# A change to a kernel

A Trainium2 kernel in raw Bass. Each change is traced through the code before it is run; then its result is given, and at the end why.

## The kernel

This version passes the check below. Parts that the changes do not touch are left out, as marked.

~~~python
import concourse.bass as bass
from concourse import mybir
from contextlib import ExitStack
def decoder_layer_program(nc, x, ctxT, wqT, wkT, wvT, woT, bv, bo, xqT, xkT, xvT,
                          w12, h1, h2, w3, columns, consts, outT):
    F32, F32R, BF16, I32 = mybir.dt.float32, mybir.dt.float32r, mybir.dt.bfloat16, mybir.dt.int32
    ALU, ACT, AX = mybir.AluOpType, mybir.ActivationFunctionType, mybir.AxisListType
    P = 128
    B, S, D = x.shape
    H, HD = 16, 16
    HID = w12.shape[1] * 128
    C = D // P
    GB = 4
    T = GB * S
    G = B // GB
    KH = HID // P
    LN_EPS, ATT_EPS, SCALE = 1e-5, 1e-6, HD ** -0.5
    NU = 4 * GB
    x2T_d = nc.dram_tensor("x2T_scratch", [D, B * S], F32, kind="Internal").ap()
    xnT_d = nc.dram_tensor("xn3T_scratch", [D, B * S], F32, kind="Internal").ap()
    parts_d = nc.dram_tensor("parts_scratch", [4, 3, D, T], BF16, kind="Internal").ap()
    def tokens(ap, g):
        v = ap.rearrange("(c p) t -> p c t", p=P)
        if isinstance(g, int):
            return v[:, :, g * T:(g + 1) * T]
        return v[:, :, bass.ds(g * T, T)]
    outer = ExitStack()
    def sem(name):
        return outer.enter_context(nc.semaphore(name))
    with outer:
        flag = outer.enter_context(nc.sbuf_tensor("inexact_flag", [1, 1], I32))
        flag_ready = sem("flag_ready")
        cols = outer.enter_context(nc.sbuf_tensor("columns_sb", [P, 4 * KH + 3 * C], F32))
        s1c, s2c, sh1c, sh2c = (cols[:, n * KH:(n + 1) * KH] for n in range(4))
        s3c, bqc, bkc = (cols[:, 4 * KH + n * C:4 * KH + (n + 1) * C] for n in range(3))
# ... lines 36 to 38 left out
        w12r = nc.alloc_sbuf_tensor_at("w12_r", [P, KH, 2, C, P], F32R, offset=base)
        h1r = nc.alloc_sbuf_tensor_at("h1_r", [P, KH, KH, P], F32R, offset=base + KH * 2 * C * P * 4)
        w_loaded = {n: sem(f"{n}_loaded") for n in ("w12a", "w12b", "h1a", "h1b", "h2", "w3")}
        EARLY = ((w12r[:, 0:half], w12[:, 0:half], "w12a"), (w12r[:, half:KH], w12[:, half:KH], "w12b"),
                 (h1r[:, 0:half], h1[:, 0:half], "h1a"))
        ctx = ExitStack()
        with ctx:
            def sb(name, shape, dt=F32):
                return ctx.enter_context(nc.sbuf_tensor(name, shape, dt))
            Q_PARTS, K_PARTS = (0, 1, 2, 0, 1, 0), (0, 0, 0, 1, 1, 2)
            KR = HD * len(Q_PARTS)
            qs, ks = sb("qs", [KR, H, T], BF16), sb("ks", [KR, H, T], BF16)
# ... lines 51 to 63 left out
            xn1T = sb("xn1T", [P, C, T])
# ... lines 65 to 67 left out
            xn2T = sb("xn2T", [P, C, T])
            x2 = sb("x2", [P, GB, D])
            xn3 = sb("xn3", [P, GB, D])
            x2T = sb("x2T", [P, C, T])
            xn3T = sb("xn3T", [P, C, T])
            ctxs = sb("ctxs", [P, C, T])
# ... lines 74 to 77 left out
            ex = sb("ex", [P, 2, T])
            qf = sb("qf", [P, C, T])
            kf = sb("kf", [P, C, T])
            qp = sb("qp", [P, 3, C, T], BF16)
            kp = sb("kp", [P, 3, C, T], BF16)
            xqs, xks = sb("xqs", [KR + 2, H, T], BF16), sb("xks", [KR + 2, H, T], BF16)
# ... lines 84 to 100 left out
            bank = [ctx.enter_context(nc.psum_tensor(f"bank{n}", [P, 512], F32)) for n in range(8)]
            NP = 3
            pb, lin_bank, sbk, ob = bank[0:NP], bank[3], bank[4:6], bank[6:8]
# ... lines 104 to 133 left out
            streams = {"start": "Q", "fill": "LQ", "first": "LQX", "mid": "TLQX", "drain": "TLX", "last": "TX", "end": "T"}
# ... lines 135 to 148 left out
            for b in range(GB):
                at = 4 * b
                plan += [("L", "lin_sums_out", b, dict(scalar=at + 5.6)),
# ... lines 152 to 159 left out
                         ("T", "ln3", b, dict(vector=.8)) if b == 3 else ("X", "ln3", b, dict(vector=at + 18.5)),
                         ("T", "x2T", b, dict(tensor=1.6 + .7 * b, scalar=1.8 + .7 * b, sync=1.9 + .7 * b))]
# ... lines 162 to 247 left out
            def _(eng):
                x_v = x.rearrange("(g b) s d -> g s b d", b=GB)
                def load_x(g):
                    src = x_v[g] if isinstance(g, int) else x_v[bass.ds(g, 1)].rearrange("g s b d -> (g s) b d")
                    eng.dma_start(x_in[:, :, :], src).then_inc(x_loaded, 16)
                def load_bits(g):
                    wait_count(eng, wbits_read, NB * g)
                    at = 0
                    for w in (w12.rearrange("p m z k o -> p m (z k o)"), h1.rearrange("p m k o -> p m (k o)"),
# ... lines 257 to 259 left out
                        src = w[:, g, :] if isinstance(g, int) else w[:, bass.ds(g, 1), :].rearrange("p m n -> p (m n)")
                        eng.dma_start(wbits[:, at:at + n], src.bitcast(I32)).then_inc(wbits_loaded, 16)
# ... lines 262 to 265 left out
                for dst, src in ((wq, wqT), (wk, wkT), (wv, wvT), (wo, woT), (xwq, xqT), (xwk, xkT), (xwv, xvT)):
                    eng.dma_start(dst[:, :, :], src.rearrange("(c p) o -> p c o", p=P)).then_inc(weights, 16)
# ... lines 268 to 284 left out
                def body(kind, i):
                    for step, n in steps(kind, "sync"):
# ... lines 287 to 291 left out
                        elif step == "x2T" and n % C == C - 1:
                            eng.wait_ge(x2T_done, 2 * C * (i - 1) + n + 1)
                            dst, src = ((x2T_d, x2T), (xnT_d, xn3T))[n // C]
                            eng.dma_start(tokens(dst, i - 1), src[:, :, :]).then_inc(stored, 16)
# ... lines 296 to 318 left out
            def _(eng):
# ... lines 320 to 325 left out
                def ln_rstd(ln, n, g, b):
                    eng.wait_ge(ln["mean_var"], GB * g + b + 1)
                    eng.tensor_tensor(ve[:, n, b:b + 1], mv[:, n, b, 1:2], eps[:, 0:1], ALU.add).then_inc(ln["ve"], 1)
# ... lines 329 to 331 left out
                def masked(g, n):
                    eng.wait_ge(lin_c, NU * g + n + 1)
                    slot = att[:, 0, n % NA, :, :]
                    eng.tensor_tensor(slot, slot, causal.rearrange("p (o s) -> p o s", o=1).broadcast_to([P, 4, S]), ALU.mult)\
                       .then_inc(lin_a, 1)
                def residual_bias(g):
# ... lines 338 to 341 left out
                    eng.tensor_tensor(xb[:, :, :], x_in[:, :, :],
                                      bob[:, :].rearrange("p (o d) -> p o d", o=1).broadcast_to([P, GB, D]),
                                      ALU.add).then_inc(xb_done, 1)
                def third(name, g, rest, parts):
                    _, rested, part2, part3, stored_, _ = PART[name]
                    eng.wait_ge(part2, g + 1)
                    eng.tensor_tensor(parts[:, 2, :, :], rest[:, :, :], parts[:, 1, :, :], ALU.subtract).then_inc(part3, 1)
                def body(kind, i):
                    for step, n in steps(kind, "gpsimd"):
                        if kind == "last" and (step, n) == ("x_divide", 2):
# ... lines 352 to 354 left out
                            for dst, src, s in EARLY:
                                eng.dma_start(dst, src).then_inc(w_loaded[s], 16)
# ... lines 357 to 376 left out
            def _(eng):
                eng.wait_ge(weights, NW)
                eng.preload_act_table(ACT.Exp)
                eng.activation(identb[:, :], ident, ACT.Copy).then_inc(act_const, 1)
                def turned(kind, c, g, ln, name, dst, last_use, per):
# ... lines 382 to 384 left out
                    eng.activation(dst[:, c, :], pbank(kind, f"{name}{c}")[:, :], ACT.Copy).then_inc(ln["xnT"], 1)
# ... lines 386 to 391 left out
                def scores_out(g, n):
                    eng.wait_ge(lin_s, NU * g + n + 1)
                    wait_count(eng, av_done[0], NU * g + n - NA + 1)
                    eng.activation(att[:, 0, n % NA, :, :], lin_bank[:, :].rearrange("p (j s) -> p j s", j=4), ACT.Copy)\
# ... lines 396 to 400 left out
                def first_part(name, g, src, parts):
# ... lines 402 to 404 left out
                    eng.activation(parts[:, 0, :, :], src[:, :, :], ACT.Copy).then_inc(part1, 1)
                def first_part_psum(kind, name, g, ready, parts, c):
# ... lines 407 to 409 left out
                    eng.activation(parts[:, 0, c, :], pbank(kind, f"{name}{c}")[:, :], ACT.Copy).then_inc(PART[name][0], 1)
                def second_part(name, g, rest, parts):
                    _, rested, part2, _, _, _ = PART[name]
                    eng.wait_ge(rested, (g + 1) * (C if name[0] == "x" else 1))
                    eng.activation(parts[:, 1, :, :], rest[:, :, :], ACT.Copy).then_inc(part2, 1)
                def sums_out(g, part, b):
                    eng.wait_ge(av_done[part], NU * g + 4 * b + 4)
                    wait_count(eng, turned_sums[part], GB * g + b)
                    eng.activation(sums[:, part, :, :], ob[part][:, :].rearrange("p (u s) -> p u s", u=4), ACT.Copy)\
                       .then_inc(sums_done[part], 1)
                def oT_out(kind, i, b):
# ... lines 421 to 423 left out
                    eng.activation(oT[:, b % 2, :, :], pbank(kind, f"on{b}")[:, 0:D].rearrange("p (c s) -> p c s", c=C),
                                   ACT.Copy).then_inc(oT_done, 1)
                def xv_out(kind, g, n):
# ... lines 427 to 431 left out
                    eng.activation(xv[:, 2 * n:2 * n + 2, :, 0:HD].rearrange("p b h d -> p (b h) d"),
                                   pbank(kind, f"xv{n}")[:, :].rearrange("p (h d) -> p h d", d=HD), ACT.Copy)\
                       .then_inc(xv_done, 1)
                def shift_out(kind, i, b):
                    eng.wait_ge(sh_psum, GB * i + b + 1)
                    wait_count(eng, sh_rows[b % 2], 32 * (2 * i + b // 2))
                    eng.activation(shiftT[:, b % 2, :],
                                   pbank(kind, f"sh{b}")[0:32, 0:S // 2].bitcast(BF16), ACT.Copy)\
# ... lines 440 to 444 left out
                def exponentials(i, n):
                    eng.wait_ge(x_s, NU * i + n + 1)
                    wait_count(eng, av_done[1], NU * i + n - NA + 1)
                    eng.activation(att[:, 1, n % NA, :, :],
                                   sbank("x_scores", n)[:, :].rearrange("p (j s) -> p j s", j=4), ACT.Exp, scale=SCALE)\
                       .then_inc(x_e, 1)
                def body(kind, i):
                    for step, n in steps(kind, "scalar"):
# ... lines 453 to 482 left out
                        elif step == "keep_x1":
# ... lines 484 to 486 left out
                            eng.activation(x2[:, :, :], x1[:, :, :], ACT.Copy).then_inc(kept, 1)
# ... lines 488 to 493 left out
                        elif step == "x2T":
# ... lines 495 to 497 left out
                            eng.activation((x2T, xn3T)[n // C][:, n % C, :], pbank(kind, f"x2T{n}")[:, :], ACT.Copy)\
# ... lines 499 to 501 left out
            def _(eng):
                eng.memset(xks[KR:KR + 2, :, :], 1.0).then_inc(const_ready, 1)
                eng.wait_ge(weights, NW)
                eng.tensor_scalar(bq1[:, :], bqc[:, :], 1.0, None, ALU.add).then_inc(bias_ready, 1)
                eng.tensor_scalar(bk1[:, :], bkc[:, :], 1.0, None, ALU.add).then_inc(bias_ready, 1)
                eng.wait_ge(bias_ready, 2)
                def mean_var(ln, n, src, g, b):
                    eng.bn_stats(stats[:, n, b, :], src[:, b, :]).then_inc(ln["stats"], 1)
# ... lines 510 to 512 left out
                def normalise(ln, n, dst, src, g, b, per, last):
# ... lines 514 to 516 left out
                    eng.tensor_scalar(dst[:, b, :], src[:, b, :], mv[:, n, b, 0:1], rstd[:, n, b:b + 1],
                                      ALU.subtract, ALU.mult).then_inc(ln["xn"], 1)
# ... lines 519 to 522 left out
                def qk_out(kind, g, t, c):
# ... lines 524 to 529 left out
                    eng.scalar_tensor_tensor((qf if t == "q" else kf)[:, c, :], pbank(kind, f"{t}{c}")[:, :],
                                             (bq1 if t == "q" else bk1)[:, c:c + 1], ex[:, c, :],
                                             ALU.add, ALU.max).then_inc(qk_done, 1)
                def rest(name, g, src, parts):
                    part1, rested, _, _, _, _ = PART[name]
                    eng.wait_ge(part1, g + 1)
                    eng.tensor_tensor(src[:, :, :], src[:, :, :], parts[:, 0, :, :], ALU.subtract).then_inc(rested, 1)
                def rest_psum(kind, name, g, dst, parts, c):
# ... lines 538 to 541 left out
                    eng.tensor_tensor(dst[:, c, :], pbank(kind, f"{name}{c}")[:, :], parts[:, 0, c, :], ALU.subtract)\
                       .then_inc(rested, 1)
                def v_out(kind, g, n):
# ... lines 545 to 549 left out
                    for b in range(2):
                        last = eng.tensor_tensor(v[:, 2 * n + b, :, 0:HD], heads(pbank(kind, f"v{n}"), b * H, H, HD),
                                                 heads(bvb, 0, H, HD), ALU.add)
                    last.then_inc(v_done, 1)
                def divide(kind, use, g, part, b):
# ... lines 555 to 557 left out
                    eng.tensor_scalar(denom[:, part, :], bank_[:, :, HD], (ATT_EPS, 0.0)[part], None, ALU.add)\
# ... lines 559 to 564 left out
                    eng.tensor_tensor(heads(o[:, part, :], 0, H, HD), bank_[:, :, 0:HD],
                                      rec[:, part, :].rearrange("p (h o) -> p h o", o=1).broadcast_to([P, H, HD]),
                                      ALU.mult).then_inc(divided[part], 1)
                def residual1(kind, g, b):
# ... lines 569 to 572 left out
                    eng.tensor_tensor(x1[:, b, :], pbank(kind, f"wo{b}")[:, 0:D], xb[:, b, :], ALU.add)\
# ... lines 574 to 581 left out
                def shift(i, b):
# ... lines 583 to 585 left out
                    eng.tensor_scalar(nshift[:, b % 2, 0, :], mx[:, b % 2, :], -1.0, None, ALU.mult).then_inc(sh_hi, 1)
                    eng.wait_ge(sh_hi, GB * i + b + 1)
                    eng.scalar_tensor_tensor(nshift[:, b % 2, 1, :], mx[:, b % 2, :], -1.0, nshift[:, b % 2, 0, :],
                                             ALU.mult, ALU.subtract).then_inc(sh_lo, 1)
                def residual2(kind, g, b):
# ... lines 591 to 594 left out
                    eng.tensor_tensor(x2[:, b, :], x2[:, b, :], o[:, 1, :], ALU.add).then_inc(x2_done, 1)
# ... lines 596 to 649 left out
            def _(eng):
# ... lines 651 to 653 left out
                def turn(kind, i, g, src, name, ready, done, n, c):
                    eng.wait_ge(ready, GB * g + GB)
                    wait_pbank(eng, kind, i, f"{name}{n}")
                    for b in range(GB):
                        mm = eng.transpose(pbank(kind, f"{name}{n}")[:, b * S:(b + 1) * S], src[:, b, c * P:(c + 1) * P], ident)
                    mm.then_inc(done, 1)
                def project(kind, i, name, w, src, done, m):
                    wait_pbank(eng, kind, i, f"{name}{m}")
                    for c in range(C):
                        mm = eng.matmul(pbank(kind, f"{name}{m}")[:, :], w[:, c, m * P:(m + 1) * P], src[:, c, :],
                                        start=(c == 0), stop=(c == C - 1))
                    mm.then_inc(done, 1)
                def values(kind, i, name, w, src, done, n):
                    wait_pbank(eng, kind, i, f"{name}{n}")
                    for b in (2 * n, 2 * n + 1):
                        for c in range(C):
                            mm = eng.matmul(pbank(kind, f"{name}{n}")[:, b % 2 * D:b % 2 * D + D],
                                            src[:, c, b * S:(b + 1) * S], w[:, c, :],
                                            start=(c == 0), stop=(c == C - 1))
                    mm.then_inc(done, 1)
                def lin_scores(i, n):
# ... lines 675 to 679 left out
                    for j in range(4):
                        mm = eng.matmul(lin_bank[:, j * S:(j + 1) * S], ks[:, h + j, b * S:(b + 1) * S],
                                        qs[:, h + j, b * S:(b + 1) * S], start=True, stop=True)
                    mm.then_inc(lin_s, 1)
                def add_up(g, part, n, vt, ready):
# ... lines 685 to 688 left out
                    for r in range(4):
                        mm = eng.matmul(ob[part][32 * r:32 * r + 32, n % 4 * S:(n % 4 + 1) * S], vt[:, b, h + r, :],
                                        att[:, part, n % NA, r, :], start=True, stop=True, tile_position=(0, 32 * r))
                    mm.then_inc(av_done[part], 1)
                def turn_sums(kind, use, i, g, part, b):
                    eng.wait_ge(sums_done[part], GB * g + b + 1)
                    wait_pbank(eng, kind, i, use)
                    for u in range(4):
                        mm = eng.transpose(pbank(kind, use)[:, u * P:(u + 1) * P], sums[:, part, u, :], ident)
                    mm.then_inc(turned_sums[part], 1)
                def turn_o(kind, i, g, b):
                    eng.wait_ge(divided[0], GB * g + b + 1)
                    wait_pbank(eng, kind, i, f"on{b}")
                    for c in range(C):
                        mm = eng.transpose(pbank(kind, f"on{b}")[:, c * S:(c + 1) * S], o[:, 0, c * P:(c + 1) * P], ident)
                    mm.then_inc(on_turned, 1)
                def out_project(kind, i, g, b):
                    eng.wait_ge(oT_done, GB * g + b + 1)
                    wait_pbank(eng, kind, i, f"wo{b}")
                    for c in range(C):
                        mm = eng.matmul(pbank(kind, f"wo{b}")[:, 0:D], oT[:, b % 2, c, :], wo[:, c, :],
                                        start=(c == 0), stop=(c == C - 1))
                    mm.then_inc(wo_psum, 1)
                def max_scores(i, n):
# ... lines 713 to 717 left out
                    for j in range(4):
                        mm = eng.matmul(sbank("max_scores", n)[:, j * S:(j + 1) * S], xqs[0:KR, h + j, b * S:(b + 1) * S],
                                        xks[0:KR, h + j, b * S:(b + 1) * S], start=True, stop=True)
                    mm.then_inc(max_psum, 1)
                def turn_shift(kind, i, b):
                    eng.wait_ge(sh_lo, GB * i + b + 1)
                    wait_pbank(eng, kind, i, f"sh{b}")
                    eng.transpose(pbank(kind, f"sh{b}")[0:32, 0:S // 2].bitcast(BF16),
                                  nshift[:, b % 2, :, :].rearrange("p a h -> p (a h)"), identb[:, :]).then_inc(sh_psum, 1)
                def x_scores(i, n):
                    b, h = n // 4, 4 * (n % 4)
                    if n % 4 == 0:
                        eng.wait_ge(sh_rows[b % 2], 32 * (2 * i + b // 2) + 32)
                    wait_sbank(eng, i, "x_scores", n)
                    for j in range(4):
                        mm = eng.matmul(sbank("x_scores", n)[:, j * S:(j + 1) * S], xks[:, h + j, b * S:(b + 1) * S],
                                        xqs[:, h + j, b * S:(b + 1) * S], start=True, stop=True)
                    mm.then_inc(x_s, 1)
                def body(kind, i):
                    if kind == "end":
                        eng.wait_ge(low_done, NB * G + 1)
                        eng.matmul(lin_bank[0:1, 0:1], low[:, NB * G:NB * G + 1], causal[:, P - 1:P], start=True, stop=True).then_inc(low_psum, 1)
                    for step, n in steps(kind, "tensor"):
                        if step == "ln1T":
                            turn(kind, i, i + 2, xn1, "ln1T", LN1["xn"], LN1["turned"], n, n)
                        elif step == "q":
                            eng.wait_ge(LN1["xnT"], C * (i + 2) + C)
                            project(kind, i, "q", wq, xn1T, qk_psum, n)
                        elif step == "k":
                            project(kind, i, "k", wk, xn1T, qk_psum, n)
                        elif step == "v":
                            values(kind, i, "v", wv, xn1T, v_psum, n)
                        elif step == "xk":
                            eng.wait_ge(ctx_loaded, 16 * (i + 1) + 16)
                            project(kind, i, "xk", xwk, ctxs, xk_psum, n)
                        elif step == "xv":
                            values(kind, i, "xv", xwv, ctxs, xv_psum, n)
                        elif step == "lin_scores":
                            lin_scores(i + 1, n)
                        elif step == "lin_sums":
                            if n == 0:
                                eng.wait_ge(v_done, 2 * (i + 1) + 2)
                            add_up(i + 1, 0, n, v, lin_a)
                        elif step == "lin_divide":
                            turn_sums(kind, f"sl{n}", i, i + 1, 0, n)
                        elif step == "lin_turn":
                            turn_o(kind, i, i + 1, n)
                        elif step == "out_project":
                            out_project(kind, i, i + 1, n)
                        elif step == "ln2T":
                            turn(kind, i, i + 1, xn2, "ln2T", LN2["xn"], LN2["turned"], n, n)
                        elif step == "xq":
                            eng.wait_ge(LN2["xnT"], C * (i + 1) + C)
                            project(kind, i, "xq", xwq, xn2T, xq_psum, n)
                        elif step == "max_scores":
                            max_scores(i, n)
                        elif step == "shift":
                            turn_shift(kind, i, n)
                        elif step == "x_scores":
                            x_scores(i, n)
                        elif step == "x_sums":
                            if n == 0:
                                eng.wait_ge(xv_done, 2 * i + 2)
                            add_up(i, 1, n, xv, x_e)
                        elif step == "x_divide":
                            turn_sums(kind, f"sx{n}", i, i, 1, n)
                        elif step == "x2T":
                            src, ready = ((x2, x2_done), (xn3, LN3["xn"]))[n // C]
                            turn(kind, i, i - 1, src, "x2T", ready, x2T_psum, n, n % C)
                each_turn(eng, body)
        ctx = ExitStack()
        with ctx:
            def sb(name, shape, dt=F32):
                return ctx.enter_context(nc.sbuf_tensor(name, shape, dt))
            sb("place_of_w12_r_and_h1_r", [P, KH * 2 * C * P + KH * KH * P])
            FA = nc.alloc_sbuf_tensor_at("general_hidden_a", [P, KH, T], F32, offset=base)
            FB = nc.alloc_sbuf_tensor_at("general_hidden_b", [P, KH, T], F32, offset=base + KH * T * 4)
            FW = nc.alloc_sbuf_tensor_at("general_weights", [P, 2, KH, P], F32, offset=base + 2 * KH * T * 4)
            h2r = sb("h2_r", [P, KH, KH, P], F32R)
            w3r = sb("w3_r", [P, C, KH, P], F32R)
            HA = sb("hidden_a", [P, 2, KH, T], F32R)
            HB = sb("hidden_b", [P, 2, KH, T], F32R)
# ... lines 800 to 807 stand in the diff
            in_loaded, res_loaded = sem("ffn_in_loaded"), sem("residual_loaded")
            hi_done, in_done = sem("in_hi"), sem("in_parts")
            gate_psum, gate_act, gate_mul, gate_full = (sem(n) for n in ("gate_psum", "gate_act", "gate_mul", "gate_full"))
            gate_hi, gate_lo = sem("gate_hi"), sem("gate_lo")
            h_psum, h_full, h_hi, h_lo = sem("h_psum"), sem("h_full"), sem("h_hi"), sem("h_lo")
            o_psum, o_done, o_stored = sem("o_psum"), sem("o_done"), sem("o_stored")
            g_loaded = [sem(f"general_weights_loaded{n}") for n in range(2)]
            out_t = sb("out_tile", [P, C, T])
            def some(n):
                return not isinstance(n, int) or n > 0
            def exact_gpsimd(eng):
                for dst, src, s in ((h1r[:, half:KH], h1[:, half:KH], "h1b"),
                                    (h2r[:, :], h2[:, :], "h2"), (w3r[:, :], w3[:, :], "w3")):
# ... lines 821 to 827 stand in the diff
                        gate_rest(i, m)
                body(0)
                with eng.Fori(1, G) as i:
                    body(i)
            def exact_sync(eng):
                eng.dma_start(xin[:, :, :], tokens(xnT_d, 0)).then_inc(in_loaded, 16)
                eng.dma_start(res[:, :, :], tokens(x2T_d, 0)).then_inc(res_loaded, 16)
                def store(i):
                    eng.wait_ge(o_done, C * i + C)
                    eng.dma_start(tokens(outT, i), out_t[:, :, :]).then_inc(o_stored, 16)
                with eng.Fori(1, G) as i:
                    eng.wait_ge(in_done, i)
                    eng.dma_start(xin[:, :, :], tokens(xnT_d, i)).then_inc(in_loaded, 16)
                    store(i - 1)
                    eng.dma_start(res[:, :, :], tokens(x2T_d, i)).then_inc(res_loaded, 16)
                store(G - 1)
                eng.wait_ge(o_stored, 16 * G)
            def exact_scalar(eng):
                eng.preload_act_table(ACT.Gelu)
                eng.activation(s1h[:, :], s1c[:, :], ACT.Copy, scale=0.5).then_inc(s1h_done, 1)
                eng.wait_ge(s1h_done, 1)
                def split_in(i):
                    eng.wait_ge(in_loaded, 16 * i + 16)
                    if some(i):
                        eng.wait_ge(gate_psum, KH * i)
# ... lines 853 to 876 stand in the diff
                split_in(0)
                def body(i, last=False):
                    for m in range(KH):
                        gates(i, m)
                        if m >= 1:
                            gate_round(i, m - 1)
                    gate_round(i, KH - 1)
                    for n in range(2 * KH):
                        hidden(i, n)
                        if n == 2 and not last:
                            split_in(i + 1)
                body(0)
                with eng.Fori(1, G - 1) as i:
                    body(i)
                body(G - 1, last=True)
            def exact_vector(eng):
                eng.scalar_tensor_tensor(s12[:, :], s1c[:, :], 0.5, s2c[:, :], ALU.mult, ALU.mult).then_inc(s12_done, 1)
                eng.wait_ge(s12_done, 1)
                def rest_in(i):
                    eng.wait_ge(hi_done, i + 1)
                    eng.tensor_tensor(xhl[:, 1, :, :], xin[:, :, :], xhl[:, 0, :, :].bitcast(F32), ALU.subtract)\
# ... lines 898 to 925 stand in the diff
                    for m in range(KH):
                        gated(i, m)
                    for n in range(2 * KH):
                        hidden_rest(i, n)
                        if n == 2 and not last:
                            rest_in(i + 1)
                    for c in range(C):
                        output(i, c)
                body(0)
                with eng.Fori(1, G - 1) as i:
                    body(i)
                body(G - 1, last=True)
            def exact_tensor(eng):
                def products(out, w, src, n):
                    for kk in range(n):
                        for part in range(2):
# ... lines 942 to 981 stand in the diff
                        for kk in range(KH):
# ... lines 983 to 989 stand in the diff
                with eng.Fori(1, G) as i:
                    body(i)
            NT = KH + 2 * KH + C
            def general_sync(eng):
                def body(i):
                    if some(i):
                        eng.wait_ge(o_done, C * i)
                    eng.dma_start(xin[:, :, :], tokens(xnT_d, i)).then_inc(in_loaded, 16)
                    eng.dma_start(res[:, :, :], tokens(x2T_d, i)).then_inc(res_loaded, 16)
                    for j in range(NT):
                        used = j - 2
                        if 0 <= used < KH:
                            eng.wait_ge(gate_psum, KH * i + used + 1)
                        elif KH <= used < 3 * KH:
                            eng.wait_ge(h_psum, 2 * KH * i + used - KH + 1)
                        if j < KH:
                            src = w12[:, j].rearrange("p z k o -> p (z k) o")
                        elif j < 2 * KH:
                            src = h1[:, j - KH]
                        elif j < 3 * KH:
                            src = h2[:, j - 2 * KH]
                        else:
                            src = w3[:, j - 3 * KH]
                        eng.dma_start(FW[:, j % 2, 0:src.shape[1], :], src).then_inc(g_loaded[j % 2], 16)
                    eng.wait_ge(o_done, C * i + C)
                    eng.dma_start(tokens(outT, i), out_t[:, :, :]).then_inc(o_stored, 16)
                body(0)
                with eng.Fori(1, G) as i:
                    body(i)
                eng.wait_ge(o_stored, 16 * G)
            def general_scalar(eng):
                eng.activation(s1h[:, :], s1c[:, :], ACT.Copy, scale=0.5).then_inc(s1h_done, 1)
                eng.wait_ge(s1h_done, 1)
                def body(i):
                    for m in range(KH):
# ... lines 1025 to 1031 stand in the diff
                        eng.wait_ge(h_psum, 2 * KH * i + n + 1)
                        eng.activation(dst[:, m, :], bank[4 + n % 4][:, :], ACT.Gelu, scale=sc[:, m:m + 1])\
                           .then_inc(h_full, 1)
                body(0)
                with eng.Fori(1, G) as i:
                    body(i)
            def general_vector(eng):
                eng.scalar_tensor_tensor(s12[:, :], s1c[:, :], 0.5, s2c[:, :], ALU.mult, ALU.mult).then_inc(s12_done, 1)
                eng.wait_ge(s12_done, 1)
# ... lines 1041 to 1047 stand in the diff
                                                 ALU.mult, ALU.mult).then_inc(gate_full, 1)
                    eng.wait_ge(res_loaded, 16 * i + 16)
                    if some(i):
                        eng.wait_ge(o_stored, 16 * i)
                    for c in range(C):
                        eng.wait_ge(o_psum, C * i + c + 1)
                        eng.scalar_tensor_tensor(out_t[:, c, :], bank[c][:, :], s3c[:, c:c + 1], res[:, c, :],
                                                 ALU.mult, ALU.add).then_inc(o_done, 1)
                body(0)
                with eng.Fori(1, G) as i:
                    body(i)
            def general_tensor(eng):
                def body(i):
                    eng.wait_ge(in_loaded, 16 * i + 16)
                    for j in range(NT):
                        eng.wait_ge(g_loaded[j % 2], 16 * (NT // 2 * i + j // 2) + 16)
                        if j < KH:
                            if j == 0 and some(i):
                                eng.wait_ge(o_done, C * i)
                            if j >= 2:
                                eng.wait_ge(gate_full, KH * i + j - 1)
                            for z in range(2):
                                for kk in range(C):
                                    mm = eng.matmul(bank[2 * j % 4 + z][:, :], FW[:, j % 2, C * z + kk, :], xin[:, kk, :],
                                                    start=(kk == 0), stop=(kk == C - 1))
                            mm.then_inc(gate_psum, 1)
                        elif j < 3 * KH:
                            n = j - KH
                            if n == 0:
                                eng.wait_ge(gate_full, KH * i + KH)
                            if n == KH:
                                eng.wait_ge(h_full, 2 * KH * i + KH)
                            if some(2 * KH * i + n - 3):
                                eng.wait_ge(h_full, 2 * KH * i + n - 3)
                            for kk in range(KH):
                                mm = eng.matmul(bank[4 + n % 4][:, :], FW[:, j % 2, kk, :], (FA, FB)[n // KH][:, kk, :],
                                                start=(kk == 0), stop=(kk == KH - 1))
                            mm.then_inc(h_psum, 1)
                        else:
                            c = j - 3 * KH
                            if c == 0:
                                eng.wait_ge(h_full, 2 * KH * i + 2 * KH)
                            for kk in range(KH):
                                mm = eng.matmul(bank[c][:, :], FW[:, j % 2, kk, :], FA[:, kk, :],
                                                start=(kk == 0), stop=(kk == KH - 1))
                            mm.then_inc(o_psum, 1)
                body(0)
                with eng.Fori(1, G) as i:
                    body(i)
            block = ctx.enter_context(nc.Block())
            def inexact(eng):
                for _, _, s in EARLY:
                    eng.wait_ge(w_loaded[s], 16)
                eng.wait_ge(flag_ready, 1)
                return eng.value_load(flag[0:1, 0:1], min_val=0, max_val=1) != 0
            @block.gpsimd
            def _(eng):
                with eng.If(inexact(eng)):
                    pass
                with eng.Else():
                    exact_gpsimd(eng)
            @block.sync
            def _(eng):
                with eng.If(inexact(eng)):
                    general_sync(eng)
                with eng.Else():
                    exact_sync(eng)
            @block.scalar
            def _(eng):
                with eng.If(inexact(eng)):
                    general_scalar(eng)
                with eng.Else():
                    exact_scalar(eng)
            @block.vector
            def _(eng):
                with eng.If(inexact(eng)):
                    general_vector(eng)
                with eng.Else():
                    exact_vector(eng)
            @block.tensor
# ... lines 1128 to 1140 left out
def kernel(**inputs):
# ... lines 1142 to 1145 left out
    B, S, D = a["x"].shape
# ... lines 1147 to 1174 left out
~~~

## The check

Each version is built for the chip and then run in the instruction-level simulator with its race detector on. The run must end, and the outputs must be finite and agree with the reference within bounds. A version can fail by a data race, a semaphore race, a deadlock, NaN or inf, wrong values, a read of memory that it has not written, or a refusal by the build. The simulator fills memory that was never written with NaN and refuses most reads of bytes that still belong to an earlier tile.

## Change 1, to the kernel above

~~~diff
--- before.py
+++ after.py
@@ -800,8 +800,8 @@
             xin = sb("ffn_in", [P, C, T])
             xhl = sb("ffn_in_parts", [P, 2, C, T], F32R)
             res = sb("ffn_residual", [P, C, T])
-            gate = sb("gate", [P, T])
-            full = sb("hidden_full", [P, 2, T])
+            gate = sb("gate", [P, 2, T])
+            full = sb("hidden_full", [P, 4, T])
             s1h, s12 = sb("s1h", [P, KH]), sb("s12", [P, KH])
             bank = [ctx.enter_context(nc.psum_tensor(f"ffn_bank{n}", [P, T], F32)) for n in range(8)]
             s1h_done, s12_done = sem("s1h_done"), sem("s12_done")
@@ -821,7 +821,7 @@
                     eng.dma_start(dst, src).then_inc(w_loaded[s], 16)
                 def gate_rest(i, m):
                     eng.wait_ge(gate_hi, KH * i + m + 1)
-                    eng.tensor_tensor(HA[:, 1, m, :], full[:, m % 2, :], HA[:, 0, m, :].bitcast(F32), ALU.subtract)\
+                    eng.tensor_tensor(HA[:, 1, m, :], full[:, m % 4, :], HA[:, 0, m, :].bitcast(F32), ALU.subtract)\
                        .then_inc(gate_lo, 1)
                 def body(i):
                     for m in range(KH):
@@ -853,24 +853,24 @@
                     eng.activation(xhl[:, 0, :, :], xin[:, :, :], ACT.Copy).then_inc(hi_done, 1)
                 def gates(i, m):
                     eng.wait_ge(gate_psum, KH * i + m + 1)
-                    if some(KH * i + m):
-                        eng.wait_ge(gate_mul, KH * i + m)
-                    eng.activation(gate[:, :], bank[2 * m % 4][:, :], ACT.Tanh, scale=s1h[:, m:m + 1])\
+                    if some(KH * i + m - 1):
+                        eng.wait_ge(gate_mul, KH * i + m - 1)
+                    eng.activation(gate[:, m % 2, :], bank[2 * m % 8][:, :], ACT.Tanh, scale=s1h[:, m:m + 1])\
                        .then_inc(gate_act, 1)
                 def gate_round(i, m):
                     eng.wait_ge(gate_full, KH * i + m + 1)
                     if m == 0 and some(i):
                         eng.wait_ge(o_psum, C * i)
-                    eng.activation(HA[:, 0, m, :], full[:, m % 2, :], ACT.Copy).then_inc(gate_hi, 1)
+                    eng.activation(HA[:, 0, m, :], full[:, m % 4, :], ACT.Copy).then_inc(gate_hi, 1)
                 def hidden(i, n):
                     m, layer = n % KH, n // KH
-                    src, dst, sc = bank[4 + n % 4], (HB, HA)[layer], (sh1c, sh2c)[layer][:, m:m + 1]
+                    src, dst, sc = bank[n % 4], (HB, HA)[layer], (sh1c, sh2c)[layer][:, m:m + 1]
                     eng.wait_ge(h_psum, 2 * KH * i + n + 1)
-                    if n >= 2:
-                        eng.wait_ge(h_lo, 2 * KH * i + n - 1)
+                    if n >= 4:
+                        eng.wait_ge(h_lo, 2 * KH * i + n - 3)
                     else:
-                        eng.wait_ge(gate_lo, KH * i + KH - 1 + n)
-                    eng.activation(full[:, n % 2, :], src[:, :], ACT.Gelu, scale=sc).then_inc(h_full, 1)
+                        eng.wait_ge(gate_lo, KH * i + KH - 3 + n)
+                    eng.activation(full[:, n % 4, :], src[:, :], ACT.Gelu, scale=sc).then_inc(h_full, 1)
                     if n == 0 and some(i):
                         eng.wait_ge(h_psum, 2 * KH * i)
                     eng.activation(dst[:, 0, m, :], src[:, :], ACT.Gelu, scale=sc).then_inc(h_hi, 1)
@@ -898,28 +898,28 @@
                        .then_inc(in_done, 1)
                 def gated(i, m):
                     eng.wait_ge(gate_act, KH * i + m + 1)
-                    f = full[:, m % 2, :]
-                    if m < 2:
+                    f = full[:, m % 4, :]
+                    if m < 4:
                         if some(i):
-                            eng.wait_ge(h_lo, 2 * KH * i)
+                            eng.wait_ge(h_lo, 2 * KH * i - 3 + m)
                     else:
-                        eng.wait_ge(gate_lo, KH * i + m - 1)
-                    eng.scalar_tensor_tensor(f, gate[:, :], 1.0, bank[2 * m % 4][:, :], ALU.add, ALU.mult)\
+                        eng.wait_ge(gate_lo, KH * i + m - 3)
+                    eng.scalar_tensor_tensor(f, gate[:, m % 2, :], 1.0, bank[2 * m % 8][:, :], ALU.add, ALU.mult)\
                        .then_inc(gate_mul, 1)
                     eng.wait_ge(gate_mul, KH * i + m + 1)
-                    eng.scalar_tensor_tensor(f, bank[2 * m % 4 + 1][:, :], s12[:, m:m + 1], f, ALU.mult, ALU.mult)\
+                    eng.scalar_tensor_tensor(f, bank[2 * m % 8 + 1][:, :], s12[:, m:m + 1], f, ALU.mult, ALU.mult)\
                        .then_inc(gate_full, 1)
                 def hidden_rest(i, n):
                     m, dst = n % KH, (HB, HA)[n // KH]
                     eng.wait_ge(h_hi, 2 * KH * i + n + 1)
-                    eng.tensor_tensor(dst[:, 1, m, :], full[:, n % 2, :], dst[:, 0, m, :].bitcast(F32), ALU.subtract)\
+                    eng.tensor_tensor(dst[:, 1, m, :], full[:, n % 4, :], dst[:, 0, m, :].bitcast(F32), ALU.subtract)\
                        .then_inc(h_lo, 1)
                 def output(i, c):
                     eng.wait_ge(o_psum, C * i + c + 1)
                     eng.wait_ge(res_loaded, 16 * i + 16)
                     if c == 0 and some(i):
                         eng.wait_ge(o_stored, 16 * i)
-                    eng.scalar_tensor_tensor(out_t[:, c, :], bank[c][:, :], s3c[:, c:c + 1], res[:, c, :],
+                    eng.scalar_tensor_tensor(out_t[:, c, :], bank[4 + c][:, :], s3c[:, c:c + 1], res[:, c, :],
                                              ALU.mult, ALU.add).then_inc(o_done, 1)
                 rest_in(0)
                 def body(i, last=False):
@@ -942,40 +942,50 @@
                             mm = eng.matmul(out[:, :], w(kk), src[:, part, kk, :],
                                             start=(kk == 0 and part == 0), stop=(kk == n - 1 and part == 1))
                     return mm
+                def hidden(i, n, tiles):
+                    m, w, src = n % KH, (h1r, h2r)[n // KH], (HA, HB)[n // KH]
+                    for kk in tiles:
+                        if n == 0:
+                            eng.wait_ge(gate_lo, KH * i + kk + 1)
+                        elif n == KH:
+                            eng.wait_ge(h_lo, 2 * KH * i + kk + 1)
+                        for part in range(2):
+                            mm = eng.matmul(bank[n % 4][:, :], w[:, m, kk, :], src[:, part, kk, :],
+                                            start=(kk == 0 and part == 0), stop=(kk == KH - 1 and part == 1))
+                    if kk == KH - 1:
+                        mm.then_inc(h_psum, 1)
                 def body(i):
                     eng.wait_ge(in_done, i + 1)
                     for m in range(KH):
                         if m == 0:
                             eng.wait_ge(w_loaded["w12a"], 16)
-                            if some(i):
-                                eng.wait_ge(o_done, C * i)
                         if m == KH // 2:
                             eng.wait_ge(w_loaded["w12b"], 16)
-                        if m >= 2:
-                            eng.wait_ge(gate_full, KH * i + m - 1)
+                        if m < 2 and some(i):
+                            eng.wait_ge(h_hi, 2 * KH * i - 2 + 2 * m)
+                        if m == 2 and some(i):
+                            eng.wait_ge(o_done, C * i)
+                        if m >= 4:
+                            eng.wait_ge(gate_full, KH * i + m - 3)
                         for z in range(2):
-                            mm = products(bank[2 * m % 4 + z], lambda kk: w12r[:, m, z, kk, :], xhl, C)
+                            mm = products(bank[2 * m % 8 + z], lambda kk: w12r[:, m, z, kk, :], xhl, C)
                         mm.then_inc(gate_psum, 1)
-                    for n in range(2 * KH):
-                        m, w, src = n % KH, (h1r, h2r)[n // KH], (HA, HB)[n // KH]
-                        if n == 0:
-                            eng.wait_ge(w_loaded["h1a"], 16)
+                    eng.wait_ge(w_loaded["h1a"], 16)
+                    eng.wait_ge(gate_full, KH * i + 5)
+                    hidden(i, 0, range(KH - 1))
+                    hidden(i, 1, range(KH - 1))
+                    hidden(i, 0, [KH - 1])
+                    hidden(i, 1, [KH - 1])
+                    for n in range(2, 2 * KH):
                         if n == KH // 2:
                             eng.wait_ge(w_loaded["h1b"], 16)
                         if n == KH:
                             eng.wait_ge(w_loaded["h2"], 16)
-                        if some(2 * KH * i + n - 3):
+                        if n >= 4:
                             eng.wait_ge(h_hi, 2 * KH * i + n - 3)
-                        for kk in range(KH):
-                            if m == 0:
-                                if n == 0:
-                                    eng.wait_ge(gate_lo, KH * i + kk + 1)
-                                else:
-                                    eng.wait_ge(h_lo, 2 * KH * i + kk + 1)
-                            for part in range(2):
-                                mm = eng.matmul(bank[4 + n % 4][:, :], w[:, m, kk, :], src[:, part, kk, :],
-                                                start=(kk == 0 and part == 0), stop=(kk == KH - 1 and part == 1))
-                        mm.then_inc(h_psum, 1)
+                        else:
+                            eng.wait_ge(gate_full, KH * i + 6)
+                        hidden(i, n, range(KH))
                     eng.wait_ge(w_loaded["w3"], 16)
                     eng.wait_ge(gate_full, KH * i + KH - 1)
                     for c in range(C):
@@ -983,7 +993,7 @@
                             if c == 0:
                                 eng.wait_ge(h_lo, 2 * KH * i + KH + kk + 1)
                             for part in range(2):
-                                mm = eng.matmul(bank[c][:, :], w3r[:, c, kk, :], HA[:, part, kk, :],
+                                mm = eng.matmul(bank[4 + c][:, :], w3r[:, c, kk, :], HA[:, part, kk, :],
                                                 start=(kk == 0 and part == 0), stop=(kk == KH - 1 and part == 1))
                         mm.then_inc(o_psum, 1)
                 body(0)
@@ -1025,7 +1035,7 @@
                         eng.wait_ge(gate_psum, KH * i + m + 1)
                         if some(KH * i + m):
                             eng.wait_ge(gate_mul, KH * i + m)
-                        eng.activation(gate[:, :], bank[2 * m % 4][:, :], ACT.Tanh, scale=s1h[:, m:m + 1])\
+                        eng.activation(gate[:, 0, :], bank[2 * m % 4][:, :], ACT.Tanh, scale=s1h[:, m:m + 1])\
                            .then_inc(gate_act, 1)
                     for n in range(2 * KH):
                         m, dst, sc = n % KH, (FB, FA)[n // KH], (sh1c, sh2c)[n // KH]
@@ -1041,7 +1051,7 @@
                 def body(i):
                     for m in range(KH):
                         eng.wait_ge(gate_act, KH * i + m + 1)
-                        eng.scalar_tensor_tensor(FA[:, m, :], gate[:, :], 1.0, bank[2 * m % 4][:, :], ALU.add, ALU.mult)\
+                        eng.scalar_tensor_tensor(FA[:, m, :], gate[:, 0, :], 1.0, bank[2 * m % 4][:, :], ALU.add, ALU.mult)\
                            .then_inc(gate_mul, 1)
                         eng.wait_ge(gate_mul, KH * i + m + 1)
                         eng.scalar_tensor_tensor(FA[:, m, :], bank[2 * m % 4 + 1][:, :], s12[:, m:m + 1], FA[:, m, :],
~~~

### Trace

1. The hunks in order.
 - Hunk 1: `gate` goes from [P,T] to [P,2,T] and `full` from [P,2,T] to [P,4,T].
 - Hunk 2: gpsimd `gate_rest` reads slot m%4 of `full`.
 - Hunk 3: in scalar `gates`, slot m%2 of `gate`, banks 2m%8 and a `gate_mul` wait one lower; in `gate_round`, slot m%4; in `hidden`, bank n%4, slot n%4 and shifted `h_lo`/`gate_lo` waits.
 - Hunk 4: vector `gated`, `hidden_rest` and `output` take the new slots, banks and waits; the output is read from bank 4+c.
 - Hunk 5: tensor gets a helper `hidden(i, n, tiles)`, new bank waits for gates, and interleaved products for n=0 and n=1.
 - Hunk 6: the output matmuls go to bank 4+c.
 - Hunks 7 and 8: the general path uses `gate[:, 0, :]`.

2. Sizes. H·HD gives D=256, so C=2, and GB=4 with S=128 gives T=512. KH is set by inputs not printed. The placement of FA, FB and FW inside `place_of_w12_r_and_h1_r` needs 4096+1024 ≤ 2048+512·KH bytes per unit of KH, so KH ≥ 6. At KH=12, h1 and h2 alone take 144 KiB and HA with HB 96 KiB, which is too much. The literals 5 and 6 in hunk 5 fit KH=8, used below: gate m=4 is on banks 0,1 and m=5 on 2,3.

3. Space at KH=8, KiB per partition: place 48, h2r 32, w3r 8, HA 32, HB 32, xin 4, xhl 8, res 4, gate 4, full 8, out_t 4. The sum is 184, plus `cols` and a few small columns. The Trainium skill gives about 208 usable KiB. The start address is partly unseen, but the margin is over 20 KiB. Each `ffn_bank` stays one 2 KiB bank and all eight existed before.

4. Are gate banks free when tensor writes them? In trip i>0:
 - m=0 writes banks 0,1. Their last users were hidden n=12 and n=13 of trip i-1, and `h_hi` for n=13 is 16(i-1)+14 = 16i-2. The wait `2 * KH * i - 2 + 2 * m` gives 16i-2.
 - m=1 writes banks 2,3, last used by n=14,15; the wait is 16i, which matches.
 - m=2 writes banks 4,5, last read by `output` c=0,1; `o_done` ≥ 2i covers both.
 - m=3 writes banks 6,7, last read by gate m=7 of trip i-1, with no wait of its own. The earlier wait for `o_done` ≥ 2i in the same stream is met by vector instructions that come after `gated(i-1,7)`, whose own `gate_full` had been consumed on the path: scalar `gate_round` waited for `gate_full` 8i before the hidden stage. Closed.
 - m=4 waits `gate_full` ≥ 8i+1 and m=7 waits 8i+4, each being the gate four earlier. `gated` waits for `gate_act`, so the tanh read is ordered too.

5. Does the hidden stage open a bank too early? n=0 and n=1 write banks 0,1 after `gate_full` ≥ 8i+5, which is gate m=4. n=2 and n=3 wait 8i+6, gate m=5, on banks 2,3. n=4 waits `h_hi` ≥ 16i+1, the last read of bank 0 by n=0; n=15 waits 16i+12, which is n=11 on bank 3. All match. Output banks 4,5 wait `gate_full` ≥ 8i+7, gate m=6. While vector still reads m=5..7 on banks 2..7, tensor writes only banks 0,1 until 8i+6. No bank conflict.

6. Does interleaving spoil accumulation? n=0 runs kk 0..6, n=1 runs kk 0..6, then kk=7 of each. Two groups are open at once, in banks 0 and 1. The Trainium skill's page "PSUM — Partial Sum Buffer" says a `first_mm` clears bits only in its own 2 KiB bank, so neither clears the other. `start` is set once at kk=0, part 0, and `stop` once at kk=7, part 1.
 `if kk == KH - 1` fires once per n, in order 0,1, so `h_psum` counts 16i+1, 16i+2 as scalar expects. n=1 has no `gate_lo` wait, but n=0 waited for the same kk beforehand in each segment.

7. Weights: n=0..3 use h1r rows 0..3, the half under "h1a"; n=4 waits "h1b"; n=8 waits "h2". The n=8 helper branch waits `h_lo` 16i+1 to 16i+8 for HB; n>8 follows it.

8. `gate` slots. `gates(i,m)` writes slot m%2, last read by `gated` m-2, whose count is 8i+m-1, exactly the new wait. At i=0, m=0 and m=1 give -1 and 0, skipped by `some`; m=2 waits 1. At i=1, m=0 waits 7, gate m=6 of trip 0, slot 0. The second vector operation does not read `gate`.

9. `full` slots, four of them.
 - Vector `gated`, m<4, i>0: slot m was last used by n=12+m, whose `h_lo` is 16(i-1)+13+m = 16i-3+m. The wait is the same.
 - m≥4: `gate_lo` ≥ 8i+m-3 is gate m-4, read by gpsimd after scalar's `gate_hi`. Both readers are covered.
 - Scalar `hidden`, n<4: slot n was last used by gate m=4+n, `gate_lo` 8i+5+n; the wait `KH * i + KH - 3 + n` is the same. n=0 gives 5, n=3 gives 8.
 - n≥4: `h_lo` ≥ 16i+n-3 is n-4. The readers `gate_round`, `gate_rest` and `hidden_rest` all use the same modulus.

10. HA and HB. `gate_round` m=0 waits `o_psum` ≥ 2i before HA is reused, though tensor's m=0 no longer waits `o_done`. Gate matmuls read `xhl`, not HA, so the removed wait guarded only banks. Layer 1 writes HA after `h_psum` 16i+9, after every layer 0 matmul. HB at n=0 still waits `h_psum` 16i. `xhl` still waits `gate_psum` 8(i+1) before `split_in(i+1)` overwrites it.

11. Could waits form a cycle? In trip 0 tensor runs gates 0..3 freely. Scalar does gates 0, gates 1, round 0; gpsimd does rest 0; vector's gate 4 needs `gate_lo` 1, reachable. Gate 4 on tensor needs `gate_full` 1, reachable. Tensor's wait for `gate_full` 5 comes after all its gates are issued, so vector and scalar can finish. Hidden 0 on scalar needs `h_psum` 1, which needs `gate_lo` 8; `gate_round(7)` precedes it on scalar. Hidden n=4 on scalar needs `h_lo` 1, given by vector after `gated(7)`. At the turn, tensor m=0 needs `h_hi` 14 of trip 0, before scalar's next gates. m=2 needs `o_done` 2, from vector after `o_psum` 2, already issued. `in_done` 2 comes from `rest_in(1)` after n=2. No cycle.

12. Same-engine hazards. The two vector operations on `f` keep `gate_mul` ≥ 8i+m+1 between them. Scalar's two GELU reads of a bank have no mutual dependence. Each counter of the exact path has a single incrementing engine. The general path keeps banks 0..3 and 4+n, its one gate slot guarded by `gate_mul`; slicing `[:, 0, :]` restores [P,T].

13. Weighing: every changed count was matched to the slot or bank it protects, with KH=8 inferred. The riskiest access is tensor's early m=0 write of banks 0,1 in the next trip, closed by `eng.wait_ge(h_hi, 2 * KH * i - 2 + 2 * m)`. The forecast is a pass; the remaining doubt is the unprinted KH.

Verdict before the run: it passes the check (chance of passing: 91 in 100).

### Result

The version passed the check.

## Why change 1 passed

A near version was refused by the build:

~~~text
AssertionError: activation free size mismatch: AP[0] has 1024 elements per partition, AP[1] has 512 elements per partition
  line 1125, in decoder_layer_program: @block.scalar
  line 1128, in _: general_scalar(eng)
  line 1045, in general_scalar: body(0)
  line 1038, in body: eng.activation(gate[:, :], bank[2 * m % 4][:, :], ACT.Tanh, scale=s1h[:, m:m + 1])\
~~~

From that version to this one:

~~~diff
--- before.py
+++ after.py
@@ -1036,5 +1036,5 @@
                         if some(KH * i + m):
                             eng.wait_ge(gate_mul, KH * i + m)
-                        eng.activation(gate[:, :], bank[2 * m % 4][:, :], ACT.Tanh, scale=s1h[:, m:m + 1])\
+                        eng.activation(gate[:, 0, :], bank[2 * m % 4][:, :], ACT.Tanh, scale=s1h[:, m:m + 1])\
                            .then_inc(gate_act, 1)
                     for n in range(2 * KH):
@@ -1052,5 +1052,5 @@
                     for m in range(KH):
                         eng.wait_ge(gate_act, KH * i + m + 1)
-                        eng.scalar_tensor_tensor(FA[:, m, :], gate[:, :], 1.0, bank[2 * m % 4][:, :], ALU.add, ALU.mult)\
+                        eng.scalar_tensor_tensor(FA[:, m, :], gate[:, 0, :], 1.0, bank[2 * m % 4][:, :], ALU.add, ALU.mult)\
                            .then_inc(gate_mul, 1)
                         eng.wait_ge(gate_mul, KH * i + m + 1)
~~~

Two places carry the risk.

The first is that `gate` is shared by two branches. Both are built, because `eng.If(inexact(eng))` and `eng.Else()` trace both bodies. Once `gate` is `[P, 2, T]`, `gate[:, :]` covers 2·512 = 1024 elements per partition, while `bank[2 * m % 4][:, :]` has 512. The near version left that slice in `general_scalar`, and the build stopped there with "AP[0] has 1024 elements per partition, AP[1] has 512". The message states the rule: an activation's output and input must have equal free sizes. `gate[:, 0, :]` restores 512. `general_vector` has the same slice; the message does not reach it, so its own refusal is likely but not run.

The second is the exact path's reuse of slots and banks, where each wait counts the previous user:
- `gate` two gates back: `gate_mul` ≥ `KH * i + m - 1`.
- `full` four back: `gate_lo` ≥ `KH * i + m - 3`.
- Banks 0 and 1 at the next trip: `h_hi` ≥ `2 * KH * i - 2 + 2 * m`, which at m=0 and KH=8 is 16i-2, the count of hidden n=13.

The two accumulation groups open at once sit in banks 0 and 1, so by the Trainium skill's PSUM page neither `first_mm` clears the other's bits.

On a chip. No chip run of this version is shown, and a pass in the simulator leaves that open.

The trace in hindsight. The forecast was right. Step 12 holds the point the near version got wrong: slicing `[:, 0, :]` "restores [P,T]". It gives it one clause, without counting 1024 against 512.

Steps 4, 5, 8 and 9 close the exact path. Recounted at KH=8, their numbers stand: 16i-2, 8i+5, 8i+m-1, 16i-3+m and 8i+5+n.



KH=8 in step 2 is inferred from unprinted inputs; the space total in step 3 also has an unseen start, and step 7 relies on `half`, whose definition is left out. The pass settles that the kernel fits and builds. Which branch the check executed is not shown.

To carry over. When a shared buffer gains a slot dimension, check every use of its name, including those in a branch the change does not otherwise alter, for equal free sizes; then match each shifted wait to the last user of the slot or bank.
